# A change to a kernel

A Trainium2 kernel in raw Bass. Each change is traced through the code before it is run; then its result is given, and at the end why.

## The inputs

The reference program's inputs, by name, type and shape:

~~~text
x: float32 [6250, 128]
src: int32 [206250]
dst: int32 [206250]
L0_gnn_W1: float32 [128, 128]
L0_gnn_b1: float32 [128]
L0_gnn_W2: float32 [256, 128]
L0_gnn_b2: float32 [128]
L0_gnn_W3: float32 [128, 128]
L0_gnn_b3: float32 [128]
L1_gnn_we_dst: float32 [128]
L1_gnn_we_src: float32 [128]
L1_gnn_be: float32 []
L1_gnn_w_proj: float32 [128, 128]
L1_gnn_b_proj: float32 [128]
L1_gnn_w1: float32 [256, 128]
L1_gnn_b1: float32 [128]
L1_gnn_w2: float32 [128, 128]
L1_gnn_b2: float32 [128]
L1_gnn_gamma: float32 [128]
L1_gnn_beta: float32 [128]
~~~

## The kernel

This version passes the check below. Parts that the changes do not touch are left out, as marked.

~~~python
import concourse.bass as bass
from concourse import mybir
from contextlib import ExitStack
N = 6250
E = 206250
F = 128
T = 128
TILES = -(-E // T)
PASS = 52
PASSES = TILES // PASS
GT = 4
GROUPS = PASS // GT
SC = PASS // 2
HC = SC // 2
LD = HC
ROWS = 124
COLS = TILES // ROWS
CH = 512
CHUNKS = N // CH
SB = CH // 128
STEPS = CHUNKS + 1
BLOCKS = SB * STEPS
NP = BLOCKS * 128
LP, LR = divmod(N - CHUNKS * CH, SB)
EVEN, ODD = (STEPS + 1) // 2, STEPS // 2
RP = 125
TAB = 132
EPS = 1e-5
SLOPE = 0.01
NEG = -1.0e38
assert TILES == PASS * PASSES == ROWS * COLS and PASS == GT * GROUPS
assert CHUNKS % 2 == 0 and LP > 0 and LR > 0 and N % RP == 0
def build(nc, x, src, dst, W1, b1, W2, b2, W3, b3, we_dst, we_src, be, w_proj, b_proj,
          w1, bb1, w2, bb2, gamma, beta, out):
    fp32, bf16, i32 = mybir.dt.float32, mybir.dt.bfloat16, mybir.dt.int32
    ALU, ACT = mybir.AluOpType, mybir.ActivationFunctionType
    ds = bass.ds
    nc.disable_value_cache = True
    p_tab = nc.dram_tensor("p_tab", (NP, F), fp32, kind="Internal").ap()
    q_tab = nc.dram_tensor("q_tab", (NP, F), fp32, kind="Internal").ap()
    x1_tab = nc.dram_tensor("x1_tab", (NP, TAB), fp32, kind="Internal").ap()
    meta = nc.dram_tensor("meta", (4, TILES * T), bf16, kind="Internal").ap()
    ld_d = nc.dram_tensor("ld_d", (1, NP), fp32, kind="Internal").ap()
    den_d = nc.dram_tensor("den_d", (1, N), fp32, kind="Internal").ap()
    inv_d = nc.dram_tensor("inv_d", (1, N), fp32, kind="Internal").ap()
    cont_d = nc.dram_tensor("cont_d", (1, TILES), fp32, kind="Internal").ap()
    ctx = ExitStack()
    with ctx:
        def sb(name, shape, dt=fp32):
            return ctx.enter_context(nc.sbuf_tensor(name, shape, dt))
        def sem(name):
            return ctx.enter_context(nc.semaphore(name))
        ident, iota_n, ones = sb("ident", [128, 128]), sb("iota_n", [128, 128]), sb("ones", [128, 128])
        W1s, W2s, Wpq, W3s = sb("W1s", [128, 128]), sb("W2s", [128, 2, 128]), sb("Wpq", [128, 2, 128]), sb("W3s", [128, 128])
        wprojs, w1s, w2s = sb("wprojs", [128, 128]), sb("w1s", [128, 2, 128]), sb("w2s", [128, 128])
# ... lines 56 to 65 left out
        X = sb("X", [128, BLOCKS, TAB])
        accT = sb("accT", [128, NP])
        G = sb("G", [128, PASS, TAB])
        ZW = 21760
        Z = sb("Z", [128, ZW])
# ... lines 71 to 75 left out
        def z(shape, dt=fp32):
# ... lines 77 to 88 left out
            if len(shape) == 3:
                part = part.rearrange("p (a b c) -> p a b c", a=shape[0], b=shape[1])
            return part
        D = z([COLS, T + 2], i32)
        S0 = z([COLS, T], i32)
# ... lines 94 to 96 left out
        xTs = [z([CH]) for _ in range(2)]
        hTs = [z([CH]) for _ in range(2)]
        pqs = [z([SB, 256]) for _ in range(2)]
        top[0] = 0
        Pwin = z([PASS, 128])
        bc = z([2, PASS * T], bf16)
        SQ = [z([CH], bf16) for _ in range(3)]
        OH = [z([CH]) for _ in range(3)]
        M1 = [z([CH]) for _ in range(3)]
        S = [z([CH]) for _ in range(3)]
        STs = [z([CH]) for _ in range(3)]
        EOH = [z([GT, 128]) for _ in range(3)]
        top[0] = 0
        cacc = z([NP])
        H = cacc
        z2 = top[0]
        near = z([2, SC * T], bf16)
        SQ2 = z([HC * T], bf16)
        OH2 = [z([HC * T]) for _ in range(2)]
        EQ = [z([HC, 128]) for _ in range(2)]
        LWd = z([2, SC * SC])
        Gs = [z([128]) for _ in range(4)]
        LW = z([2, 128])
        mts = [z([3, T], bf16) for _ in range(2)]
        fw, bk, mM, low, lg = (z([T]) for _ in range(5))
        dif, exd = z([T + 1]), z([T + 1])
        top[0] = z2
        rec, Y, mn, mx, ex, ctxb, h1 = ([z([CH]) for _ in range(2)] for _ in range(7))
        outs = [z([SB, 128]) for _ in range(2)]
        inv = z([N])[0:1, :]
        dens = sb("dens", [128, N // RP])
        stg = [sb(f"stg{i}", [128, CH]) for i in range(2)]
        lrow = [EQ[p].rearrange("p a b -> p (a b)")[0:1, 0:CH] for p in range(2)]
        lprod = [EQ[p][:, SB:2 * SB, :] for p in range(2)]
        nrm = [OH2[p].rearrange("p (a b) -> p a b", a=HC)[:, 0:SB, :] for p in range(2)]
        run = sb("run", [128, 2, SC + 1])
        carry = sb("carry", [128, 1])
        evr = sb("evr", [128, 2, 2, SC])
        bank = [ctx.enter_context(nc.psum_tensor(f"bank{i}", [128, 512], fp32)) for i in range(8)]
        weights_in, x_in, lists_in, base_in, rows_in = (sem(n) for n in ("weights_in", "x_in", "lists_in", "base_in", "rows_in"))
        consts, pads, prep = sem("consts"), sem("pads"), sem("prep")
        x_st = [sem(f"x_st{i}") for i in range(2)]
        xt_tr, xt_cp, h_mm, h_ev, pq_mm, pq_ev = (sem(n) for n in ("xt_tr", "xt_cp", "h_mm", "h_ev", "pq_mm", "pq_ev"))
        pq_out = [sem(f"pq_out{i}") for i in range(2)]
        meta_out, cont_out, list_tr, list_ev = sem("meta_out"), sem("cont_out"), sem("list_tr"), sem("list_ev")
        idx_ok = sem("idx_ok")
        landed = [sem(f"landed{g}") for g in range(GROUPS)]
        win_in = [sem(f"win_in{g}") for g in range(GROUPS)]
        bc_in = [sem(f"bc_in{i}") for i in range(2)]
        dist_ok, oh_ok, x_mm, relu_ok, v_mm, scan_ok, s_tr, st_ok, eoh_ok, o_mm, acc_ok = (sem(n) for n in (
            "dist_ok", "oh_ok", "x_mm", "relu_ok", "v_mm", "scan_ok", "s_tr", "st_ok", "eoh_ok", "o_mm", "acc_ok"))
        n1_st, n1_tr, n1_add, n1_bn, stat_ok, sq_ok = (sem(n) for n in ("n1_st", "n1_tr", "n1_add", "n1_bn", "stat_ok", "sq_ok"))
        sc1_ok, nm_ok, lp_ok, ls_ok, cp_ok, n1_t2, x1t_ok, ld_mm, ldb_ok, tab_out = (sem(n) for n in (
            "sc1_ok", "nm_ok", "lp_ok", "ls_ok", "cp_ok", "n1_t2", "x1t_ok", "ld_mm", "ldb_ok", "tab_out"))
        cleared = sem("cleared")
        meta_in = [sem(f"meta_in{i}") for i in range(2)]
        rows_landed = [sem(f"rows_landed{i}") for i in range(2)]
        ld_put, lw_tr, lw_ok, near_in, lw_in = [sem(f"ld_put{i}") for i in range(2)], sem("lw_tr"), sem("lw_ok"), [sem(f"near_in{i}") for i in range(2)], [sem(f"lw_in{i}") for i in range(2)]
        sq2_a, oh2_ok, z_ld, z_mm, low_ok, lg_ok, sc_ok, last_tr, run_ok, run_tr, cr, dif_ok, exp_ok, ev_tr, ev_ok = (sem(n) for n in (
            "sq2_a", "oh2_ok", "z_ld", "z_mm", "low_ok", "lg_ok", "sc_ok", "last_tr", "run_ok", "run_tr", "cr", "dif_ok", "exp_ok", "ev_tr", "ev_ok"))
        eq_ok, gs_ok, t_mm, sum_ok = sem("eq_ok"), sem("gs_ok"), sem("t_mm"), sem("sum_ok")
        y_ok, c_mm, mm_ok, ex_ok, ctx_ok, h1_mm, h1_ok, h2_mm, h2_ok, bn_ok = (sem(n) for n in (
            "y_ok", "c_mm", "mm_ok", "ex_ok", "ctx_ok", "h1_mm", "h1_ok", "h2_mm", "h2_ok", "bn_ok"))
        aff_ok, n2_st, n2_tr, n2_add, n2_bn, stat2_ok, sq2_ok, sc2_ok, nm2_ok = (sem(n) for n in (
            "aff_ok", "n2_st", "n2_tr", "n2_add", "n2_bn", "stat2_ok", "sq2_ok", "sc2_ok", "nm2_ok"))
        den_out, den_in, inv_ok, inv_out, inv_in, rec_ok = (sem(n) for n in ("den_out", "den_in", "inv_ok", "inv_out", "inv_in", "rec_ok"))
        out_done = [sem(f"out_done{i}") for i in range(2)]
        turns = {e: sem(f"turns_{e}") for e in ("pool", "act", "dve", "dve_waits", "pe", "sp")}
        def after(eng, s, n):
            if not isinstance(n, int) or n > 0:
                eng.wait_ge(s, n)
        def settle(eng, name):
            eng.sem_inc(turns[name], 1)
        def over(eng, full, stages, width=None, tail=None):
            lag = max(k for k, _ in stages)
            first = 4
            def step(h, p, static):
                for k, f in stages:
                    if static and not 0 <= h - k <= full:
                        continue
                    f(h - k, (p - k) % 2, tail if static and h - k == full else width)
            for h in range(first):
                step(h, h % 2, True)
            assert lag <= first and full % 2 == 0
            with eng.Fori(first // 2, full // 2) as i:
                step(i * 2, 0, False)
                step(i * 2 + 1, 1, False)
            for h in range(full, full + 1 + lag):
                step(h, h % 2, True)
        def groups(eng, stages):
            def a_pass(i, upto=GROUPS):
                for g in range(upto):
                    for k, f in stages:
                        gg, ii = (g - k, i) if g >= k else (g - k + GROUPS, i - 1)
                        if isinstance(i, int) and (ii < 0 or ii >= PASSES):
                            continue
                        f(ii * GROUPS + gg, gg, ii)
            a_pass(0)
            with eng.Fori(1, PASSES) as i:
                a_pass(i)
            a_pass(PASSES, max(k for k, _ in stages))
        def bases(engine, t, n):
            _, got = nc.values_load_multi_w_load_instructions(base[0:1, ds(t, n)], engines=(engine,), min_val=0, max_val=NP - 128,
                                                             skip_runtime_bounds_check_because="a destination is a node, so below N")
            return got
        def step_of(h):
            return X[:, ds(h * SB, SB), 0:F]
        def block_of(h, b):
            return X[:, ds(h * SB + b, 1), 0:F].rearrange("p a b -> p (a b)")
        def in_order(a):
            return a.rearrange("f (q b) -> f q b", b=SB)
        def by_block(a):
            return a.rearrange("f (b q) -> f q b", b=SB)
        def used2(k, g):
            return k if g == 0 else k - 1
        def ring(g):
            return 2 if g == GROUPS - 1 else g % 2
        def stage(eng, unit, parity):
            def f(h, p, w):
                if p == parity:
                    after(eng, xt_tr, h - 1)
                    settle(eng, ("pool", "dve_waits")[parity])
                    unit.tensor_copy(stg[p][:, :].rearrange("p (b f) -> p b f", b=SB), step_of(h)).then_inc(x_st[p], 2)
            return f
        block = ctx.enter_context(nc.Block())
        @block.sync
        def _(sp):
# ... lines 224 to 231 left out
            def store_pq(h, p, w):
                sp.wait_ge(pq_ev, 2 * h + 2)
                settle(sp, "sp")
                for tab, o in ((p_tab, 0), (q_tab, 128)):
                    sp.dma_start(tab[ds(h * CH, CH), :].rearrange("(p b) f -> p b f", b=SB),
                                 pqs[p][:, :, o:o + 128]).then_inc(pq_out[p], 16)
# ... lines 238 to 251 left out
            def windows(i, g):
                at = bases(mybir.EngineType.SP, i * PASS + g * GT, GT)
                after(sp, x_mm, (i - 1) * GROUPS + g + 1)
                settle(sp, "sp")
                for j in range(GT):
                    sp.dma_start(Pwin[:, g * GT + j, :], p_tab[ds(at[j], 128), :]).then_inc(win_in[g], 16)
            def spread(i, half):
                a, b = ((0, 7), (7, GROUPS))[half]
                after(sp, scan_ok, (i - 1) * GROUPS + b)
                after(sp, dist_ok, (i - 1) * GROUPS + b)
                settle(sp, "sp")
                for k in range(2):
                    sp.dma_start(bc[:, k, a * CH:b * CH],
                                 meta[k:k + 1, ds(i * (PASS * T) + a * CH, (b - a) * CH)].broadcast_to([128, (b - a) * CH])).then_inc(bc_in[half], 16)
            def first_layer(i):
                spread(i, 0)
                for g in range(7):
                    windows(i, g)
                spread(i, 1)
                for g in range(7, GROUPS):
                    windows(i, g)
# ... lines 273 to 275 left out
            def store_tab(h, p, w):
                sp.wait_ge(cp_ok, h + 1)
                sp.wait_ge(ls_ok, h + 1)
                settle(sp, "sp")
                sp.dma_start(x1_tab[ds(h * CH, CH), :].rearrange("(p b) f -> p b f", b=SB), X[:, ds(h * SB, SB), :]).then_inc(tab_out, 16)
            def store_ld(h, p, w):
                sp.wait_ge(ldb_ok, h + 1)
                settle(sp, "sp")
                sp.dma_start(ld_d[:, ds(h * CH, CH)], lrow[p]).then_inc(ld_put[p], 16)
# ... lines 285 to 287 left out
            def load_group(i, s):
# ... lines 289 to 295 left out
                sp.dma_start(mts[s][0:SC], meta[1:4, ds(q * (SC * T), SC * T)].rearrange("k (t e) -> t k e", e=T)).then_inc(meta_in[s], 16)
                sp.dma_start(near[:, s, :], meta[0:1, ds(q * (SC * T), SC * T)].broadcast_to([128, SC * T])).then_inc(near_in[s], 16)
                for c in range(2):
                    at = bases(mybir.EngineType.SP, q * SC + c * HC, HC)
                    for j in range(HC):
                        sp.dma_start(LW[c * HC + j:c * HC + j + 1, s, :], ld_d[0:1, ds(at[j], 128)]).then_inc(lw_in[s], 16)
            for s in range(2):
                load_group(0, s)
            with sp.Fori(1, PASSES) as i:
                for s in range(2):
                    load_group(i, s)
            sp.wait_ge(sum_ok, TILES)
            sp.dma_start(den_d[:, :], cacc[127:128, 0:N]).then_inc(den_out, 16)
            sp.wait_ge(den_out, 16)
# ... lines 310 to 314 left out
            def store_out(h, p, w):
                sp.wait_ge(nm2_ok, h + 1)
                settle(sp, "sp")
                if w:
                    sp.dma_start(out[CHUNKS * CH:N - LR, :].rearrange("(p b) f -> p b f", b=SB), outs[p][0:LP]).then_inc(out_done[p], 16)
                    sp.dma_start(out[N - LR:N, :].rearrange("(p b) f -> p b f", b=LR), outs[p][LP:LP + 1, 0:LR, :]).then_inc(out_done[p], 16)
                else:
                    sp.dma_start(out[ds(h * CH, CH), :].rearrange("(p b) f -> p b f", b=SB), outs[p]).then_inc(out_done[p], 16)
# ... lines 323 to 326 left out
        def _(pool):
# ... lines 328 to 332 left out
            nc.gpsimd.memset(X[:, :, F:F + 1], 1.0).then_inc(pads, 1)
            nc.gpsimd.iota(iota_n[:, :], pattern=[[1, 128]], base=0, channel_multiplier=0, allow_small_or_imprecise_dtypes=True).then_inc(consts, 1)
            nc.gpsimd.iota(neg_p, pattern=[[0, 1]], base=0, channel_multiplier=-1, allow_small_or_imprecise_dtypes=True).then_inc(consts, 1)
            nc.gpsimd.memset(ones[:, :], 1.0).then_inc(consts, 1)
            nc.gpsimd.memset(eps[:, :], EPS).then_inc(consts, 1)
            nc.gpsimd.memset(run[:, :, :], NEG).then_inc(consts, 1)
# ... lines 339 to 345 left out
            pool.dma_start(D[0:1, 0, 1:T + 2], dst[0:T + 1].rearrange("(a n) -> a n", a=1)).then_inc(lists_in, 16)
            pool.dma_start(D[1:ROWS, 0, 0:T + 2], bass.AP(dst.tensor, T - 1, [[T, ROWS - 1], [1, T + 2]])).then_inc(lists_in, 16)
            pool.dma_start(D[0:ROWS, 1:COLS - 1, 0:T + 2], bass.AP(dst.tensor, whole - 1, [[T, ROWS], [whole, COLS - 2], [1, T + 2]])).then_inc(lists_in, 16)
            pool.dma_start(D[0:ROWS - 1, COLS - 1, 0:T + 2], bass.AP(dst.tensor, end - 1, [[T, ROWS - 1], [1, T + 2]])).then_inc(lists_in, 16)
            pool.dma_start(D[ROWS - 1:ROWS, COLS - 1, 0:E - (TILES - 1) * T + 1], dst[(TILES - 1) * T - 1:E].rearrange("(a n) -> a n", a=1)).then_inc(lists_in, 16)
            pool.dma_start(S0[0:ROWS, 0:COLS - 1, :], src[0:end].rearrange("(c p e) -> p c e", p=ROWS, e=T)).then_inc(lists_in, 16)
# ... lines 352 to 355 left out
            def indices(i, s, free):
                for f, n in free:
                    after(pool, f, n)
                settle(pool, "pool")
                nc.gpsimd.tensor_copy(idx[:, s * half:(s + 1) * half], srcT[:, ds(i * PASS + s * half, half)]).then_inc(idx_ok, 1)
            pool.wait_ge(x_in, 16 * (STEPS + 1))
            over(pool, CHUNKS, [(0, stage(pool, nc.gpsimd, 0))])
            pool.wait_ge(list_ev, 4)
            pool.wait_ge(pq_out[0], 32 * EVEN)
            pool.wait_ge(pq_out[1], 32 * ODD)
            def gather_q(i):
                indices(i, 0, [(landed[g], i * 64) for g in range(7)])
                pool.wait_ge(idx_ok, i * 2 + 1)
                for g in range(GROUPS):
                    if g == 6:
                        indices(i, 1, [(landed[u], i * 64) for u in range(7, GROUPS)] + [(landed[6], i * 64)])
                        pool.wait_ge(idx_ok, i * 2 + 2)
                    after(pool, x_mm, (i - 1) * GROUPS + g + 1)
                    settle(pool, "pool")
                    for j in range(g * GT, g * GT + GT):
                        pool.indirect_dma_start(G[:, j, 0:F], None, q_tab[:, :],
                                                bass.IndirectOffsetOnAxis(ap=idx[:, j:j + 1], axis=0)).then_inc(landed[g], 16)
# ... lines 378 to 383 left out
            def src_product(h, p, w):
                pool.wait_ge(nm_ok, h + 1)
                settle(pool, "pool")
                after(pool, ls_ok, h - 1)
                settle(pool, "pool")
                nc.gpsimd.tensor_tensor(lprod[p], nrm[p], wsrc_row[:, :].unsqueeze(1).broadcast_to([128, SB, F]), ALU.mult).then_inc(lp_ok, 1)
            pool.wait_ge(weights_in, 16 * 18)
            over(pool, CHUNKS, [(0, src_product)])
            for g in range(GROUPS):
                pool.wait_ge(landed[g], 64 * PASSES)
            pool.wait_ge(tab_out, 16 * STEPS)
            def gather_x1(i):
                for s in range(2):
                    indices(i, s, [(rows_landed[s], i * (16 * SC))])
                    pool.wait_ge(idx_ok, (i + PASSES) * 2 + s + 1)
                    for j in range(SC):
                        if j % HC == 0:
                            after(pool, gs_ok, (i - 1) * PASS + s * SC + j + HC)
                            after(pool, z_mm, i * 2 + s - 1)
                            settle(pool, "pool")
                        u = s * SC + j
                        pool.indirect_dma_start(G[:, u, :], None, x1_tab[:, :],
                                                bass.IndirectOffsetOnAxis(ap=idx[:, u:u + 1], axis=0)).then_inc(rows_landed[s], 16)
# ... lines 407 to 410 left out
        def _(act):
# ... lines 412 to 418 left out
            with nc.allow_non_contiguous_dma(reason="a few vectors"):
                for to, of in ((B1, b1), (B3, b3), (BB1, bb1), (BB2, bb2), (GAM, gamma),
                               (BET, beta), (WDST, we_dst)):
                    act.dma_start(to, of.rearrange("(n a) -> n a", a=1)).then_inc(weights_in, 16)
                act.dma_start(BE, be.rearrange("(n a) -> n a", a=1).broadcast_to([128, 1])).then_inc(weights_in, 16)
            act.wait_ge(weights_in, 16 * 18)
            act.wait_ge(consts, 7)
            def x_evac(h, p, w):
                act.wait_ge(xt_tr, h + 1)
                after(act, h_mm, h - 1)
                nc.scalar.copy(xTs[p], bank[p][:, :]).then_inc(xt_cp, 1)
            def h_evac(h, p, w):
                act.wait_ge(h_mm, h + 1)
                after(act, pq_mm, h - 1)
                nc.scalar.activation(hTs[p], bank[2 + p][:, :], ACT.Identity, bias=B1).then_inc(h_ev, 1)
            def keep_list(to, n):
                for c in range(0, COLS, 4):
                    w = min(4, COLS - c)
                    act.wait_ge(list_tr, n * COLS + c + w)
                    nc.scalar.copy(to[:, c * ROWS:(c + w) * ROWS], bank[6 + (n * 4 + c // 4) % 2][:, 0:w * ROWS]).then_inc(list_ev, 1)
# ... lines 439 to 442 left out
            def distance(k, g, i):
                act.wait_ge(bc_in[0 if g < 7 else 1], i * 32 + 32)
                after(act, oh_ok, k - 1)
                nc.scalar.activation(SQ[ring(g)], bc[:, 0, g * CH:(g + 1) * CH], ACT.Square, bias=neg_p).then_inc(dist_ok, 1)
            def one_hot(k, g, i):
                act.wait_ge(dist_ok, k + 1)
                after(act, x_mm, k - 1)
                nc.scalar.activation(OH[ring(g)], SQ[ring(g)], ACT.Relu, bias=ones[:, 0:1], scale=-1.0).then_inc(oh_ok, 1)
            def relu(k, g, i):
                act.wait_ge(x_mm, k + 1)
                after(act, v_mm, k - 1)
                nc.scalar.activation(M1[ring(g)], bank[g % 2][:, :], ACT.Relu).then_inc(relu_ok, 1)
            def evac(k, g, i):
                act.wait_ge(s_tr, k + 1)
                after(act, o_mm, k - 1)
                nc.scalar.copy(STs[ring(g)], bank[4 + g % 2][:, :]).then_inc(st_ok, 1)
            groups(act, [(0, distance), (1, relu), (0, one_hot), (4, evac)])
            act.wait_ge(acc_ok, TILES)
            def bias_relu(h, p, w):
                after(act, n1_tr, h - 1)
                settle(act, "act")
                nc.scalar.activation(by_block(stg[p][:, :]), in_order(accT[:, ds(h * CH, CH)]), ACT.Relu, bias=B3).then_inc(n1_st, 1)
# ... lines 465 to 467 left out
            def keep(h, p, w):
                act.wait_ge(nm_ok, h + 1)
                settle(act, "act")
                nc.scalar.copy(step_of(h), nrm[p]).then_inc(cp_ok, 1)
            def keep_t(h, p, w):
                act.wait_ge(n1_t2, h + 1)
                settle(act, "act")
                nc.scalar.copy(in_order(accT[:, ds(h * CH, CH)]), by_block(bank[2 + p][:, :])).then_inc(x1t_ok, 1)
            def keep_ld(h, p, w):
                act.wait_ge(ld_mm, h + 1)
                after(act, ld_put[p], (h - p) * 8)
                settle(act, "act")
                nc.scalar.activation(lrow[p], bank[4 + p][0:1, :], ACT.Identity, bias=BE[0:1, :]).then_inc(ldb_ok, 1)
            over(act, CHUNKS, [(0, keep), (0, keep_t), (1, keep_ld)])
            def near_square(q, s, c):
                i = 2 * q + c
                if c == 0:
                    act.wait_ge(near_in[s], (q - s) * 8 + 16)
                after(act, oh2_ok, i)
                nc.scalar.activation(SQ2, near[:, s, c * HC * T:(c + 1) * HC * T], ACT.Square, bias=neg_p).then_inc(sq2_a, 1)
            def near_hot(q, s, c):
                act.wait_ge(sq2_a, 2 * q + c + 1)
                after(act, z_ld, (q - 1) * SC + (c + 1) * HC)
                nc.scalar.activation(OH2[c], SQ2, ACT.Relu, bias=ones[:, 0:1], scale=-1.0).then_inc(oh2_ok, 1)
            def spread_windows(q, s):
                act.wait_ge(lw_tr, q + 1)
                after(act, z_ld, (q - 1) * SC)
                nc.scalar.copy(LWd[:, s, 0:SC * SC:SC + 1], bank[7][:, 64:64 + SC]).then_inc(lw_ok, 1)
            def weights(q, s, more):
# ... lines 497 to 508 left out
                after(act, gs_ok, (q - 1) * SC)
                nc.scalar.copy(evr[:, s], bank[7][:, 0:2 * SC].rearrange("p (a t) -> p a t", a=2)).then_inc(ev_ok, 1)
            def scale_rows(q, s, j):
                t = q * SC + j
                u = (s * SC + j) % 4
                if j == 0:
                    act.wait_ge(ev_ok, q + 1)
                after(act, t_mm, t - 3)
                nc.scalar.activation(Gs[u], G[:, s * SC + j, 1:F + 1], ACT.Copy, scale=evr[:, s, 0, j:j + 1]).then_inc(gs_ok, 1)
            def second(i, last=False):
                for s in range(2):
                    q = i * 2 + s
                    more = not (last and s == 1)
                    weights(q, s, more)
                    for j in range(SC):
                        scale_rows(q, s, j)
                        if more and j == SC // 5:
                            near_square(q + 1, 1 - s, 1)
                        if more and j == 2 * (SC // 5):
                            near_hot(q + 1, 1 - s, 1)
# ... lines 529 to 537 left out
            def spread_inv(c, p, w):
                act.wait_ge(c_mm, c + 1)
                after(act, y_ok, c - 1)
                nc.scalar.copy(rec[p][:, 0:w], bank[6 + p][:, 0:w]).then_inc(rec_ok, 1)
            def expo(c, p, w):
                act.wait_ge(mm_ok, c + 1)
                after(act, ctx_ok, c - 1)
                nc.scalar.activation(ex[p][:, 0:w], mn[p][:, 0:w], ACT.Exp).then_inc(ex_ok, 1)
            def relu1(c, p, w):
                act.wait_ge(h1_mm, c + 1)
                after(act, h2_mm, c - 1)
                nc.scalar.activation(h1[p][:, 0:w], bank[2 + p][:, 0:w], ACT.Relu, bias=BB1).then_inc(h1_ok, 1)
            def relu2(c, p, w):
                act.wait_ge(h2_mm, c + 1)
                settle(act, "act")
                nc.scalar.activation(H[:, ds(c * CH, w)], bank[4 + p][:, 0:w], ACT.Relu, bias=BB2).then_inc(h2_ok, 1)
# ... lines 554 to 557 left out
            def affine(h, p, w):
                after(act, n2_tr, h - 1)
                settle(act, "act")
                nc.scalar.activation(by_block(stg[p][:, :]), in_order(H[:, ds(h * CH, CH)]), ACT.Identity, bias=shf[:, :], scale=scl[:, :]).then_inc(n2_st, 1)
# ... lines 562 to 565 left out
        def _(pe):
            pe.wait_ge(consts, 7)
            def tr_x(h, p, w):
                pe.wait_ge(x_st[p], h - p + 2)
                after(pe, xt_cp, h - 1)
                for b in range(SB):
                    last = nc.tensor.transpose(bank[p][:, b * 128:(b + 1) * 128], stg[p][:, b * 128:(b + 1) * 128], ident[:, :])
                last.then_inc(xt_tr, 1)
            def mm_h(h, p, w):
                pe.wait_ge(xt_cp, h + 1)
                after(pe, h_ev, h - 1)
                nc.tensor.matmul(bank[2 + p][:, :], W1s[:, :], xTs[p], start=True, stop=True).then_inc(h_mm, 1)
            def mm_pq(h, p, w):
                pe.wait_ge(h_ev, h + 1)
                after(pe, pq_ev, 2 * h - 2)
                for b in range(SB):
                    last = nc.tensor.matmul(bank[4 + 2 * p + b // 2][:, b % 2 * 256:(b % 2 + 1) * 256], hTs[p][:, b * 128:(b + 1) * 128],
                                            Wpq[:, :, :].rearrange("k a n -> k (a n)"), start=True, stop=True)
                last.then_inc(pq_mm, 1)
            def tr_list(of, n, need):
                pe.wait_ge(prep, need)
                for c in range(COLS):
                    u = n * 4 + c // 4
                    if c % 4 == 0:
                        after(pe, list_ev, u - 1)
                    nc.tensor.transpose(bank[6 + u % 2][:, c % 4 * ROWS:(c % 4 + 1) * ROWS], of[0:ROWS, c, :],
                                        ident[0:ROWS, 0:ROWS]).then_inc(list_tr, 1)
            tr_list(srcF, 0, 1)
# ... lines 594 to 596 left out
            over(pe, CHUNKS, [(0, tr_x), (1, mm_h), (2, mm_pq)])
            pe.wait_ge(pq_ev, 2 * STEPS)
            tr_list(rel, 1, 3)
            tr_list(relend, 2, 6)
            def pre(k, g, i):
                pe.wait_ge(landed[g], i * 64 + 64)
                pe.wait_ge(win_in[g], i * 64 + 64)
                pe.wait_ge(oh_ok, k + 1)
                after(pe, relu_ok, used2(k, g))
                for j in range(GT):
                    o = bank[g % 2][:, j * 128:(j + 1) * 128]
                    nc.tensor.matmul(o, G[:, g * GT + j, 0:F], ident[:, :], start=True, stop=False)
                    last = nc.tensor.matmul(o, Pwin[:, g * GT + j, :], OH[ring(g)][:, j * 128:(j + 1) * 128], start=False, stop=True)
                last.then_inc(x_mm, 1)
            def mm3(k, g, i):
                pe.wait_ge(relu_ok, k + 1)
                after(pe, scan_ok, used2(k, g))
                nc.tensor.matmul(bank[2 + g % 2][:, :], W3s[:, :], M1[ring(g)], start=True, stop=True).then_inc(v_mm, 1)
            def tr_s(k, g, i):
                pe.wait_ge(scan_ok, k + 1)
                after(pe, st_ok, used2(k, g))
                for j in range(GT):
                    last = nc.tensor.transpose(bank[4 + g % 2][:, j * 128:(j + 1) * 128], S[ring(g)][:, j * 128:(j + 1) * 128], ident[:, :])
                last.then_inc(s_tr, 1)
            def pick(k, g, i):
                pe.wait_ge(st_ok, k + 1)
                pe.wait_ge(eoh_ok, k + 1)
                after(pe, acc_ok, used2(k, g) * GT)
                for j in range(GT):
                    last = nc.tensor.matmul(bank[6 + g % 2][:, j * 128:(j + 1) * 128], STs[ring(g)][:, j * 128:(j + 1) * 128],
                                            EOH[ring(g)][:, j, :], start=True, stop=True)
                last.then_inc(o_mm, 1)
            groups(pe, [(0, pre), (1, mm3), (3, tr_s), (5, pick)])
            def tr_1(h, p, w):
                pe.wait_ge(n1_st, h + 1)
                after(pe, n1_add, h - 1)
                for b in range(SB):
                    last = nc.tensor.transpose(bank[p][:, b * 128:(b + 1) * 128], stg[p][:, b * 128:(b + 1) * 128], ident[:, :])
                last.then_inc(n1_tr, 1)
            over(pe, CHUNKS, [(0, tr_1)])
            def tr_2(h, p, w):
                pe.wait_ge(nm_ok, h + 1)
                after(pe, x1t_ok, h - 1)
                for b in range(SB):
                    last = nc.tensor.transpose(bank[2 + p][:, b * 128:(b + 1) * 128], nrm[p][:, b, :], ident[:, :])
                last.then_inc(n1_t2, 1)
            def mm_ld(h, p, w):
                pe.wait_ge(x1t_ok, h + 1)
                after(pe, ldb_ok, h - 1)
                settle(pe, "pe")
                nc.tensor.matmul(bank[4 + p][0:1, :], WDST, accT[:, ds(h * CH, CH)], start=True, stop=True).then_inc(ld_mm, 1)
            over(pe, CHUNKS, [(0, tr_2), (1, mm_ld)])
            def tr_windows(q, s):
                pe.wait_ge(lw_in[s], (q - s) * (8 * SC) + 16 * SC)
                after(pe, lw_ok, q)
                settle(pe, "pe")
                nc.tensor.transpose(bank[7][:, 64:64 + SC], LW[0:SC, s, :], ident[0:SC, 0:SC]).then_inc(lw_tr, 1)
            def dst_logit(q, s, j):
                if j == 0:
                    pe.wait_ge(lw_ok, q + 1)
                    after(pe, dif_ok, q - 1)
                if j % HC == 0:
                    pe.wait_ge(oh2_ok, 2 * q + j // HC + 1)
                nc.tensor.matmul(bank[4 + s][0:SC, 0:T], LWd[:, s, j * SC:(j + 1) * SC], OH2[j // HC][:, j % HC * T:(j % HC + 1) * T],
                                 start=(j == 0), stop=False).then_inc(z_ld, 1)
            def softmax_mm(i, s, more):
                q = i * 2 + s
                pe.wait_ge(rows_landed[s], (i + 1) * (16 * SC))
                nc.tensor.matmul(bank[4 + s][0:SC, 0:T], G[:, s * SC:(s + 1) * SC, F + 1], ident[:, :], start=False, stop=True).then_inc(z_mm, 1)
                pe.wait_ge(sc_ok, 3 * q + 1)
                after(pe, run_ok, 2 * q)
                settle(pe, "pe")
                nc.tensor.matmul(bank[6][0:1, 0:SC], fw[0:SC, T - 1:T], ident[0:SC, 0:SC], start=True, stop=True).then_inc(last_tr, 1)
                pe.wait_ge(run_ok, 2 * q + 2)
                after(pe, cr, 3 * q)
                settle(pe, "pe")
                nc.tensor.matmul(bank[6][0:SC, 64:65], run[0:1, s, 0:SC], ones[0:1, 0:1], start=True, stop=True).then_inc(run_tr, 1)
                if more:
                    tr_windows(q + 1, 1 - s)
                pe.wait_ge(exp_ok, q + 1)
                after(pe, ev_ok, q)
                settle(pe, "pe")
                nc.tensor.transpose(bank[7][:, 0:SC], exd[0:SC, 0:T], ident[0:SC, 0:SC])
                nc.tensor.matmul(bank[7][:, SC:2 * SC], exd[0:SC, T:T + 1].broadcast_to([SC, 128]), ident[0:SC, 0:SC],
                                 start=True, stop=True).then_inc(ev_tr, 1)
            def sums(q, s, j):
                t = q * SC + j
                u = (s * SC + j) % 4
                pe.wait_ge(gs_ok, t + 1)
                if j % HC == 0:
                    pe.wait_ge(eq_ok, 2 * q + j // HC + 1)
                after(pe, sum_ok, t - 3)
                nc.tensor.matmul(bank[u][:, 0:128], Gs[u], EQ[j // HC][:, j % HC, :], start=True, stop=True).then_inc(t_mm, 1)
            def second(i, last=False):
                for s in range(2):
                    q = i * 2 + s
                    more = not (last and s == 1)
                    softmax_mm(i, s, more)
                    if more:
                        for j in range(3):
                            dst_logit(q + 1, 1 - s, j)
                    for j in range(SC):
                        sums(q, s, j)
                        if more and j >= 3:
                            dst_logit(q + 1, 1 - s, j)
            tr_windows(0, 0)
            for j in range(SC):
                dst_logit(0, 0, j)
            second(0)
            with pe.Fori(1, PASSES - 1) as i:
                second(i)
            second(PASSES - 1, last=True)
            def mm_c(c, p, w):
                after(pe, y_ok, c - 1)
                after(pe, rec_ok, c - 1)
                nc.tensor.matmul(bank[p][:, 0:w], wprojs[:, :], cacc[:, ds(c * CH, w)], start=True, stop=True)
                nc.tensor.matmul(bank[6 + p][:, 0:w], ones[0:1, :], inv[:, ds(c * CH, w)], start=True, stop=True).then_inc(c_mm, 1)
            def mm_h1(c, p, w):
                pe.wait_ge(ctx_ok, c + 1)
                after(pe, h1_ok, c - 1)
                nc.tensor.matmul(bank[2 + p][:, 0:w], w1s[:, 0, :], ctxb[p][:, 0:w], start=True, stop=False)
                nc.tensor.matmul(bank[2 + p][:, 0:w], w1s[:, 1, :], accT[:, ds(c * CH, w)], start=False, stop=True).then_inc(h1_mm, 1)
            def mm_h2(c, p, w):
                pe.wait_ge(h1_ok, c + 1)
                after(pe, h2_ok, c - 1)
                nc.tensor.matmul(bank[4 + p][:, 0:w], w2s[:, :], h1[p][:, 0:w], start=True, stop=True).then_inc(h2_mm, 1)
            pe.wait_ge(sum_ok, TILES)
            pe.wait_ge(inv_in, 16)
            over(pe, CHUNKS, [(0, mm_c), (2, mm_h1), (3, mm_h2)], width=CH, tail=N - CHUNKS * CH)
            def tr_3(h, p, w):
                pe.wait_ge(n2_st, h + 1)
                after(pe, n2_add, h - 1)
                for b in range(SB):
                    last = nc.tensor.transpose(bank[p][:, b * 128:(b + 1) * 128], stg[p][:, b * 128:(b + 1) * 128], ident[:, :])
                last.then_inc(n2_tr, 1)
            over(pe, CHUNKS, [(0, tr_3)])
        @block.vector
        def _(dve):
            v = nc.vector
            done = [0]
            def chain(ins):
                done[0] += 1
                ins.then_inc(turns["dve"], 1)
                dve.wait_ge(turns["dve"], done[0])
            R = slice(0, ROWS)
# ... lines 742 to 748 left out
            def ev_pq(h, p, w):
                dve.wait_ge(pq_mm, h + 1)
                after(dve, pq_out[p], (h - p) * 16)
                for c in range(2):
                    v.tensor_tensor(pqs[p][:, 2 * c:2 * c + 2, :], bank[4 + 2 * p + c][:, :].rearrange("p (b n) -> p b n", b=2),
                                    brow[:, :, :].rearrange("p a n -> p (a n)").unsqueeze(1).broadcast_to([128, 2, 256]), ALU.add).then_inc(pq_ev, 1)
            dve.wait_ge(x_in, 16 * (STEPS + 1))
            over(dve, CHUNKS, [(0, stage(dve, v, 1)), (3, ev_pq)])
            here, before, next_ = D[R, :, 1:T + 1], D[R, :, 0:T], D[R, :, 2:T + 2]
            v.tensor_tensor(rel[R], here, D[R, :, 1:2].broadcast_to([ROWS, COLS, T]), ALU.subtract).then_inc(prep, 1)
            chain(v.tensor_tensor(flag[R], here, before, ALU.not_equal))
            dve.wait_ge(prep, 3)
            v.tensor_copy(metaS[R, 0], rel[R])
            v.tensor_scalar(metaS[R, 3], rel[R], 0.0, NEG, ALU.not_equal, ALU.mult)
            chain(v.tensor_scalar(metaS[R, 1], flag[R], NEG, None, ALU.mult))
            chain(v.tensor_scalar(contS[R, :], rel[R, :, T - 1:T].rearrange("p c e -> p (c e)"), 0.0, None, ALU.not_equal))
            v.scalar_tensor_tensor(out=contS[R, :], in0=contS[R, :], scalar=NEG, in1=metaS[R, 1, :, 0:1].rearrange("p c e -> p (c e)"),
                                   op0=ALU.mult, op1=ALU.add).then_inc(prep, 1)
            chain(v.tensor_tensor(flag[R], next_, here, ALU.not_equal))
            v.tensor_scalar(metaS[R, 2], flag[R], NEG, None, ALU.mult).then_inc(prep, 1)
            chain(v.scalar_tensor_tensor(out=relend[R], in0=rel[R], scalar=1.0, in1=flag[R], op0=ALU.add, op1=ALU.mult))
            chain(v.tensor_scalar(relend[R], relend[R], -1.0, None, ALU.add))
            v.engine_nop().then_inc(prep, 2)
            dve.wait_ge(list_ev, 12)
# ... lines 773 to 776 left out
            def scan(k, g, i):
                dve.wait_ge(v_mm, k + 1)
                after(dve, s_tr, k - 1)
                after(dve, scan_ok, k)
                first = isinstance(k, int) and k == 0
                v.tensor_tensor_scan(out=S[ring(g)], data0=bc[:, 1, g * CH:(g + 1) * CH], data1=bank[2 + g % 2][:, :],
                                     initial=NEG if first else S[ring((g - 1) % GROUPS)][:, CH - 1:CH], op0=ALU.add, op1=ALU.max).then_inc(scan_ok, 1)
            def ends(k, g, i):
                after(dve, o_mm, k - 1)
                v.tensor_tensor(EOH[ring(g)], iota_n[:, :].unsqueeze(1).broadcast_to([128, GT, 128]),
                                endT[:, ds(k * GT, GT)].unsqueeze(2).broadcast_to([128, GT, 128]), ALU.is_equal).then_inc(eoh_ok, 1)
            def add_up(j):
                def f(k, g, i):
                    if j == 0:
                        at[0] = bases(mybir.EngineType.DVE, k * GT, GT)
                    win = accT[:, ds(at[0][j], 128)]
                    if j == 0:
                        dve.wait_ge(o_mm, k + 1)
                    after(dve, acc_ok, k * GT + j)
                    v.tensor_tensor(win, win, bank[6 + g % 2][:, j * 128:(j + 1) * 128], ALU.add).then_inc(acc_ok, 1)
                return f
            groups(dve, [(6, add_up(0)), (2, scan), (6, add_up(1)), (4, ends), (6, add_up(2)), (6, add_up(3))])
            def add_to_x(sem_tr, sem_add):
                def f(h, p, w):
                    dve.wait_ge(sem_tr, h + 1)
                    xs = step_of(h)
                    v.tensor_tensor(xs, xs, bank[p][:, :].rearrange("p (b f) -> p b f", b=SB), ALU.add).then_inc(sem_add, 1)
                return f
            def row_stats(sem_add, sem_bn):
                def f(h, p, w):
                    dve.wait_ge(sem_add, h + 1)
                    settle(dve, "dve_waits")
                    for b in range(SB):
                        v.bn_stats(stats[:, ds(h * SB + b, 1), :].rearrange("p a b -> p (a b)"), block_of(h, b)).then_inc(sem_bn, 1)
                return f
            def moments(sem_bn, ready):
                dve.wait_ge(sem_bn, BLOCKS)
                me, ve, mo, vo = (stats[:, :, k] for k in (1, 2, 4, 5))
                chain(v.tensor_tensor(tmp[:, :], me, mo, ALU.subtract))
                chain(v.tensor_tensor(mean[:, :], me, mo, ALU.add))
                chain(v.tensor_tensor(var[:, :], ve, vo, ALU.add))
                chain(v.tensor_tensor(tmp[:, :], tmp[:, :], tmp[:, :], ALU.mult))
                chain(v.tensor_scalar(mean[:, :], mean[:, :], 0.5, None, ALU.mult))
                chain(v.tensor_scalar(tmp[:, :], tmp[:, :], 0.25, None, ALU.mult))
                v.scalar_tensor_tensor(out=var[:, :], in0=var[:, :], scalar=1.0 / F, in1=tmp[:, :], op0=ALU.mult, op1=ALU.add).then_inc(ready, 1)
            def scales(sq):
                dve.wait_ge(sq, 1)
                chain(v.reciprocal(rstd[:, :], tmp[:, :]))
                chain(v.scalar_tensor_tensor(out=nmr[:, :], in0=mean[:, :], scalar=-1.0, in1=rstd[:, :], op0=ALU.mult, op1=ALU.mult))
            dve.wait_ge(x_in, 16 * (STEPS + 1))
            over(dve, CHUNKS, [(0, add_to_x(n1_tr, n1_add)), (1, row_stats(n1_add, n1_bn))])
            moments(n1_bn, stat_ok)
            scales(sq_ok)
            def scale_step(done, scaled):
                def f(h, p, w):
                    after(dve, done, h - 1)
                    v.tensor_tensor(stg[p][:, :].rearrange("p (b f) -> p b f", b=SB), step_of(h),
                                    rstd[:, ds(h * SB, SB)].unsqueeze(2).broadcast_to([128, SB, F]), ALU.mult).then_inc(scaled, 1)
                return f
            def shifted(p, h, to):
                return v.tensor_tensor(to, stg[p][:, :].rearrange("p (b f) -> p b f", b=SB),
                                       nmr[:, ds(h * SB, SB)].unsqueeze(2).broadcast_to([128, SB, F]), ALU.add)
            def shift_step(h, p, w):
                dve.wait_ge(sc1_ok, h + 1)
                after(dve, cp_ok, h - 1)
                after(dve, n1_t2, h - 1)
                after(dve, lp_ok, h - 1)
                shifted(p, h, nrm[p]).then_inc(nm_ok, 1)
            def src_logit(h, p, w):
                dve.wait_ge(lp_ok, h + 1)
                v.tensor_reduce(out=X[:, ds(h * SB, SB), F + 1:F + 2].rearrange("p a b -> p (a b)"), in_=lprod[p],
                                axis=mybir.AxisListType.X, op=ALU.add).then_inc(ls_ok, 1)
            over(dve, CHUNKS, [(0, scale_step(nm_ok, sc1_ok)), (1, shift_step), (3, src_logit)])
            def softmax(i, s):
                q = i * 2 + s
                logits = bank[4 + s][0:SC, 0:T]
                starts, finishes, others = (mts[s][0:SC, k, :] for k in range(3))
                dve.wait_ge(low_ok, q + 1)
                after(dve, dif_ok, q)
                v.tensor_tensor(lg[0:SC, :], logits, low[0:SC, :], ALU.max).then_inc(lg_ok, 1)
                dve.wait_ge(lg_ok, q + 1)
                dve.wait_ge(meta_in[s], i * 16 + 16)
                after(dve, last_tr, q)
                v.tensor_tensor_scan(out=fw[0:SC, :], data0=starts, data1=lg[0:SC, :], initial=NEG, op0=ALU.add, op1=ALU.max).then_inc(sc_ok, 1)
                v.tensor_tensor_scan(out=bk[0:SC, ::-1], data0=finishes[:, ::-1], data1=lg[0:SC, ::-1], initial=NEG, op0=ALU.add, op1=ALU.max).then_inc(sc_ok, 1)
                after(dve, run_tr, q - 1)
                v.tensor_copy(run[0:1, s, 0:1], run[0:1, 1 - s, SC:SC + 1]).then_inc(run_ok, 1)
                dve.wait_ge(last_tr, q + 1)
                dve.wait_ge(run_ok, 2 * q + 1)
                v.tensor_tensor_scan(out=run[0:1, s, 1:SC + 1], data0=cont[:, ds(q * SC, SC)], data1=bank[6][0:1, 0:SC],
                                     initial=run[0:1, s, 0:1], op0=ALU.add, op1=ALU.max).then_inc(run_ok, 1)
                dve.wait_ge(sc_ok, 3 * q + 2)
                v.tensor_tensor(mM[0:SC, :], fw[0:SC, :], bk[0:SC, :], ALU.max).then_inc(sc_ok, 1)
                dve.wait_ge(run_tr, q + 1)
                v.tensor_tensor(carry[0:SC, :], bank[6][0:SC, 64:65], starts[:, 0:1], ALU.add).then_inc(cr, 1)
                dve.wait_ge(cr, 3 * q + 1)
                dve.wait_ge(sc_ok, 3 * q + 3)
                v.scalar_tensor_tensor(out=mM[0:SC, :], in0=others, scalar=carry[0:SC, :], in1=mM[0:SC, :], op0=ALU.add, op1=ALU.max).then_inc(cr, 1)
                dve.wait_ge(cr, 3 * q + 2)
                after(dve, exp_ok, q)
                v.tensor_tensor(dif[0:SC, T:T + 1], carry[0:SC, :], mM[0:SC, 0:1], ALU.subtract).then_inc(cr, 1)
                dve.wait_ge(cr, 3 * q + 3)
                v.tensor_tensor(dif[0:SC, 0:T], lg[0:SC, :], mM[0:SC, :], ALU.subtract).then_inc(dif_ok, 1)
            def columns(q, c):
                after(dve, t_mm, (q - 1) * SC + (c + 1) * HC)
                v.tensor_tensor(EQ[c], iota_n[:, :].unsqueeze(1).broadcast_to([128, HC, 128]),
                                relT[:, ds(q * SC + c * HC, HC)].unsqueeze(2).broadcast_to([128, HC, 128]), ALU.is_equal).then_inc(eq_ok, 1)
            def sum_up(q, s, j, at):
                t = q * SC + j
                win = cacc[:, ds(at[j % LD], 128)]
                dve.wait_ge(t_mm, t + 1)
                after(dve, sum_ok, t)
                v.scalar_tensor_tensor(out=win, in0=win, scalar=evr[:, s, 1, j:j + 1], in1=bank[(s * SC + j) % 4][:, 0:128],
                                       op0=ALU.mult, op1=ALU.add).then_inc(sum_ok, 1)
            def second(i):
                for s in range(2):
                    q = i * 2 + s
                    softmax(i, s)
                    columns(q, 0)
                    for j in range(SC):
                        if j % LD == 0:
                            here = bases(mybir.EngineType.DVE, q * SC + j, LD)
                        sum_up(q, s, j, here)
                        if j == 1:
                            columns(q, 1)
            dve.wait_ge(ls_ok, STEPS)
            dve.wait_ge(cleared, 2)
            second(0)
            with dve.Fori(1, PASSES) as i:
                second(i)
            def ratio(c, p, w):
                dve.wait_ge(c_mm, c + 1)
                dve.wait_ge(rec_ok, c + 1)
                after(dve, mm_ok, c - 1)
                v.tensor_tensor(Y[p][:, 0:w], bank[p][:, 0:w], rec[p][:, 0:w], ALU.mult).then_inc(y_ok, 1)
            def signs(c, p, w):
                dve.wait_ge(y_ok, c + 1)
                after(dve, ctx_ok, c - 1)
                v.tensor_scalar(mx[p][:, 0:w], Y[p][:, 0:w], 0.0, None, ALU.max)
                v.tensor_scalar(mn[p][:, 0:w], Y[p][:, 0:w], 0.0, None, ALU.min).then_inc(mm_ok, 1)
            def elu(c, p, w):
                dve.wait_ge(ex_ok, c + 1)
                dve.wait_ge(mm_ok, c + 1)
                after(dve, h1_mm, c - 1)
                v.scalar_tensor_tensor(out=ctxb[p][:, 0:w], in0=ex[p][:, 0:w], scalar=-1.0, in1=mx[p][:, 0:w], op0=ALU.add, op1=ALU.add).then_inc(ctx_ok, 1)
            def col_stats(c, p, w):
                dve.wait_ge(h2_ok, c + 1)
                settle(dve, "dve_waits")
                v.bn_stats(bnst[:, ds(c, 1), :].rearrange("p a b -> p (a b)"), H[:, ds(c * CH, w)]).then_inc(bn_ok, 1)
            dve.wait_ge(den_in, 16)
            v.reciprocal(dens[0:RP, :], dens[0:RP, :]).then_inc(inv_ok, 1)
            over(dve, CHUNKS, [(0, ratio), (0, signs), (1, elu), (4, col_stats)], width=CH, tail=N - CHUNKS * CH)
            dve.wait_ge(bn_ok, CHUNKS + 1)
            v.bn_aggr(bnmv[:, :], bnst[:, :, :].rearrange("p a b -> p (a b)")).then_inc(aff_ok, 2)
            dve.wait_ge(aff_ok, 3)
            v.reciprocal(scl[:, :], scl[:, :]).then_inc(aff_ok, 1)
            dve.wait_ge(aff_ok, 4)
            v.tensor_tensor(scl[:, :], scl[:, :], GAM, ALU.mult).then_inc(aff_ok, 1)
            dve.wait_ge(aff_ok, 5)
            v.scalar_tensor_tensor(out=shf[:, :], in0=bnmv[:, 0:1], scalar=-1.0, in1=scl[:, :], op0=ALU.mult, op1=ALU.mult).then_inc(aff_ok, 1)
            dve.wait_ge(aff_ok, 6)
            v.tensor_tensor(shf[:, :], shf[:, :], BET, ALU.add).then_inc(aff_ok, 1)
            over(dve, CHUNKS, [(0, add_to_x(n2_tr, n2_add)), (1, row_stats(n2_add, n2_bn))])
            moments(n2_bn, stat2_ok)
            scales(sq2_ok)
            def finish(h, p, w):
                dve.wait_ge(sc2_ok, h + 1)
                after(dve, out_done[p], (h - p) * 8)
                shifted(p, h, outs[p]).then_inc(nm2_ok, 1)
            over(dve, CHUNKS, [(0, scale_step(nm2_ok, sc2_ok)), (1, finish)])
_INS = ['x', 'src', 'dst', 'L0_gnn_W1', 'L0_gnn_b1', 'L0_gnn_W2', 'L0_gnn_b2', 'L0_gnn_W3', 'L0_gnn_b3',
        'L1_gnn_we_dst', 'L1_gnn_we_src', 'L1_gnn_be', 'L1_gnn_w_proj', 'L1_gnn_b_proj', 'L1_gnn_w1', 'L1_gnn_b1',
        'L1_gnn_w2', 'L1_gnn_b2', 'L1_gnn_gamma', 'L1_gnn_beta']
def kernel(**inputs):
# ... lines 951 to 956 left out
    for name in _INS:
        a = _np.ascontiguousarray(inputs[name])
        arrays[f"in_{name}"] = a
        args.append(nc.dram_tensor(f"in_{name}", a.shape, _mybir.dt.from_np(a.dtype), kind="ExternalInput").ap())
    args.append(nc.dram_tensor("out_0", (N, F), _mybir.dt.float32, kind="ExternalOutput").ap())
    build(nc, *args)
    r = _run(nc, [arrays], core_ids=[0])
    return r.results[0]["out_0"]
~~~

## The check

Each version is built for the chip and then run in the instruction-level simulator with its race detector on. The run must end, and the outputs must be finite and agree with the reference within bounds. A version can fail by a data race, a semaphore race, a deadlock, NaN or inf, wrong values, a read of memory that it has not written, or a refusal by the build. The simulator fills memory that was never written with NaN and refuses most reads of bytes that still belong to an earlier tile.

## Change 1, to the kernel above

~~~diff
--- before.py
+++ after.py
@@ -133,6 +133,7 @@
         carry = sb("carry", [128, 1])
         evr = sb("evr", [128, 2, 2, SC])
         bank = [ctx.enter_context(nc.psum_tensor(f"bank{i}", [128, 512], fp32)) for i in range(8)]
+        iota_p = bank[7][:, 256:384]
         weights_in, x_in, lists_in, base_in, rows_in = (sem(n) for n in ("weights_in", "x_in", "lists_in", "base_in", "rows_in"))
         consts, pads, prep = sem("consts"), sem("pads"), sem("prep")
         x_st = [sem(f"x_st{i}") for i in range(2)]
@@ -879,7 +880,7 @@
                 v.tensor_tensor(dif[0:SC, 0:T], lg[0:SC, :], mM[0:SC, :], ALU.subtract).then_inc(dif_ok, 1)
             def columns(q, c):
                 after(dve, t_mm, (q - 1) * SC + (c + 1) * HC)
-                v.tensor_tensor(EQ[c], iota_n[:, :].unsqueeze(1).broadcast_to([128, HC, 128]),
+                v.tensor_tensor(EQ[c], iota_p.unsqueeze(1).broadcast_to([128, HC, 128]),
                                 relT[:, ds(q * SC + c * HC, HC)].unsqueeze(2).broadcast_to([128, HC, 128]), ALU.is_equal).then_inc(eq_ok, 1)
             def sum_up(q, s, j, at):
                 t = q * SC + j
@@ -899,6 +900,7 @@
                         sum_up(q, s, j, here)
                         if j == 1:
                             columns(q, 1)
+            chain(v.tensor_copy(iota_p, iota_n[:, :]))
             dve.wait_ge(ls_ok, STEPS)
             dve.wait_ge(cleared, 2)
             second(0)
~~~

### Trace

1. The hunks, in order.
 - Hunk 1 names `iota_p = bank[7][:, 256:384]`: 128 fp32 columns, bytes 1024 to 1535 of bank 7, all 128 partitions.
 - Hunk 2 makes `columns` take in0 from `iota_p` instead of SBUF `iota_n`; output `EQ[c]`, in1 `relT` and semaphore `eq_ok` stay.
 - Hunk 3 adds `chain(v.tensor_copy(iota_p, iota_n[:, :]))` on DVE before `dve.wait_ge(ls_ok, STEPS)`, touching `turns["dve"]`.

2. Constants: TILES = 1612, PASSES = 31, PASS = 52, SC = 26, HC = 13, GROUPS = 13. One `columns` call writes 13*128 = 1664 elements per partition.

3. Is the new operand legal? DVE may read PSUM, and only one tensor input lies there (`relT` is in the other operand, used by `is_equal` into SBUF). The copy writes fp32, a 4-byte type. The shape [128, 128] with unsqueeze and broadcast to [128, 13, 128] matches the old one. Legal.

4. Does the added `chain` disturb the count? `done[0]` rises at build time and each call increments `turns["dve"]` once. It stands outside any `Fori`, and later `moments` and `scales` calls take the next numbers. `settle` on DVE uses `turns_dve_waits`, another semaphore. The count stays exact, and the wait also orders the copy before the first `columns`.

5. Do the bytes survive? Bank 7 users in the second phase are `bank[7][:, 64:64 + SC]` (columns 64 to 89) and `bank[7][:, 0:SC]` plus `bank[7][:, SC:2 * SC]` (0 to 51). None reaches 256. The `start=True` matmul clears written bits over the bank, not data. Earlier `pick` used all of bank 7, but its readers `add_up` precede the copy on DVE, and every pick has completed through `o_mm`. After the second phase, `mm_c` overwrites bank 7, but `columns` is finished by then because PE waits `sum_ok` at TILES. The values remain 0..127.

6. Bytes are disjoint, but are the accesses to the bank ordered? The Trainium skill's PSUM page says two engines touching one bank and one 32-partition quadrant together collide even at disjoint columns, reads included. So every PE write and ACT read of bank 7 must be ordered against `columns`.

7. Trip q = 0. DVE ends `softmax` with `dif ... .then_inc(dif_ok, 1)` and at once issues `columns(0, 0)`; its wait `after(dve, t_mm, (q - 1) * SC + (c + 1) * HC)` is for -13, so none. At 1664 elements, one PSUM operand in fp32, it runs at one element per cycle, about 1.7 us or more.

8. Meanwhile PE waits `pe.wait_ge(exp_ok, q + 1)` and then issues `nc.tensor.transpose(bank[7][:, 0:SC], exd[0:SC, 0:T], ...)` and the broadcast matmul into columns 26 to 51. The producer of `exp_ok` is in the left-out part of `weights`; `dif_ok` is the input's readiness by its name. Its exponent is over 129 columns, a few hundred ns on ACT. Does any line make PE wait for `eq_ok` before that? `eq_ok` appears only in `sums`, `pe.wait_ge(eq_ok, 2 * q + j // HC + 1)`, which comes after the bank 7 writes. So the PE write lands in an interval where DVE is reading bank 7, over all four quadrants.

9. The ACT side: `nc.scalar.copy(evr[:, s], bank[7][:, 0:2 * SC]...)` waits for `gs_ok` on the printed line. For q = 0 that wait vanishes. Nothing printed on it names `eq_ok`, so ACT also can read bank 7 beside `columns(0, 0)`.

10. Other pairs. `tr_windows(q + 1, 1 - s)` waits `lw_in` and `lw_ok` only, so it can fall beside `columns(q, 0)` as well. For a middle trip, q = 30, `columns(30, 0)` waits `t_mm` 29*26 + 13 = 767, an earlier event that says nothing of the bank 7 writes of q = 30. The last trip, q = 61, has no `tr_windows` but keeps the `exd` writes. `columns(q, 1)` comes after `sum_up` j = 1, which needs `t_mm` at q*26 + 2 and so follows `gs_ok` and `ev_ok`. That orders it behind this q's `exd` writes and evacuation.

11. Did the old code share banks this way? `columns` read SBUF only, and bank 7's PE writes and ACT reads are tied by `lw_tr`, `lw_ok`, `ev_tr`, `ev_ok`. The DVE reader is the new party.

12. Weighing: values, counts and legality hold. The unordered DVE read of bank 7 against PE's `exd` transpose occurs from q = 0, with timing that makes a real overlap nearly unavoidable. The forecast is a race report in the form of a PSUM bank conflict; wrong values would only be its consequence.

Verdict before the run: it fails with a data race (chance of passing: 6 in 100).

### Result

The version failed with a data race.

~~~text
PsumBankConflict: PSUM bank conflict (core 0): PE WRITE(bank7) and the earlier DVE WRITE(bank7) both use PSUM bank 7, partitions 0-31, and nothing orders them: the earlier instruction is DVE instruction #2580 and engine PE is only synchronized with DVE instructions through #2579.
Prior Instruction I-12170 : DVE TensorCopy out=[dt.float32@bank7_set+256:[[512, 128], [1, 128]]] in=[dt.float32@iota_n_set:[[128, 128], [1, 128]]]  update:S[turns_dve]++1
Current Instruction I-7152 :  PE Matmult out=[dt.float32@bank7_set+64:[[512, 128], [1, 26]]] in=[dt.float32@ident_set:[[128, 26], [1, 26]], dt.float32@Z_set+19336:[[21760, 26], [1, 128]]] start_tensor_calc=True stop_tensor_calc=True is_transpose=True tile_size=(32, 128) tile_position=(0, 0)  update:S[lw_tr]++1
~~~

## Why change 1 failed

Another version passed the same check. Against the failing version:

~~~diff
--- before.py
+++ after.py
@@ -133,7 +133,10 @@
         carry = sb("carry", [128, 1])
         evr = sb("evr", [128, 2, 2, SC])
         bank = [ctx.enter_context(nc.psum_tensor(f"bank{i}", [128, 512], fp32)) for i in range(8)]
-        iota_p = bank[7][:, 256:384]
+        iota_p = bank[3][:, 0:128]
+        def sum_bank(s, j):
+            u = s * HC + j // 2
+            return bank[u % 2][:, j % 2 * 128:(j % 2 + 1) * 128]
         weights_in, x_in, lists_in, base_in, rows_in = (sem(n) for n in ("weights_in", "x_in", "lists_in", "base_in", "rows_in"))
         consts, pads, prep = sem("consts"), sem("pads"), sem("prep")
         x_st = [sem(f"x_st{i}") for i in range(2)]
@@ -155,7 +158,7 @@
         ld_put, lw_tr, lw_ok, near_in, lw_in = [sem(f"ld_put{i}") for i in range(2)], sem("lw_tr"), sem("lw_ok"), [sem(f"near_in{i}") for i in range(2)], [sem(f"lw_in{i}") for i in range(2)]
         sq2_a, oh2_ok, z_ld, z_mm, low_ok, lg_ok, sc_ok, last_tr, run_ok, run_tr, cr, dif_ok, exp_ok, ev_tr, ev_ok = (sem(n) for n in (
             "sq2_a", "oh2_ok", "z_ld", "z_mm", "low_ok", "lg_ok", "sc_ok", "last_tr", "run_ok", "run_tr", "cr", "dif_ok", "exp_ok", "ev_tr", "ev_ok"))
-        eq_ok, gs_ok, t_mm, sum_ok = sem("eq_ok"), sem("gs_ok"), sem("t_mm"), sem("sum_ok")
+        eq_ok, gs_ok, t_mm, sum_ok, iota_ok = sem("eq_ok"), sem("gs_ok"), sem("t_mm"), sem("sum_ok"), sem("iota_ok")
         y_ok, c_mm, mm_ok, ex_ok, ctx_ok, h1_mm, h1_ok, h2_mm, h2_ok, bn_ok = (sem(n) for n in (
             "y_ok", "c_mm", "mm_ok", "ex_ok", "ctx_ok", "h1_mm", "h1_ok", "h2_mm", "h2_ok", "bn_ok"))
         aff_ok, n2_st, n2_tr, n2_add, n2_bn, stat2_ok, sq2_ok, sc2_ok, nm2_ok = (sem(n) for n in (
@@ -683,11 +686,12 @@
             def sums(q, s, j):
                 t = q * SC + j
                 u = (s * SC + j) % 4
+                if j % 2 == 0:
+                    after(pe, sum_ok, t - 2)
                 pe.wait_ge(gs_ok, t + 1)
                 if j % HC == 0:
                     pe.wait_ge(eq_ok, 2 * q + j // HC + 1)
-                after(pe, sum_ok, t - 3)
-                nc.tensor.matmul(bank[u][:, 0:128], Gs[u], EQ[j // HC][:, j % HC, :], start=True, stop=True).then_inc(t_mm, 1)
+                nc.tensor.matmul(sum_bank(s, j), Gs[u], EQ[j // HC][:, j % HC, :], start=True, stop=True).then_inc(t_mm, 1)
             def second(i, last=False):
                 for s in range(2):
                     q = i * 2 + s
@@ -700,6 +704,8 @@
                         sums(q, s, j)
                         if more and j >= 3:
                             dst_logit(q + 1, 1 - s, j)
+            pe.wait_ge(x1t_ok, STEPS)
+            nc.tensor.matmul(iota_p, ones[0:1, :], iota_n[0:1, :], start=True, stop=True).then_inc(iota_ok, 1)
             tr_windows(0, 0)
             for j in range(SC):
                 dst_logit(0, 0, j)
@@ -885,9 +891,10 @@
             def sum_up(q, s, j, at):
                 t = q * SC + j
                 win = cacc[:, ds(at[j % LD], 128)]
-                dve.wait_ge(t_mm, t + 1)
+                if j % 2 == 0:
+                    dve.wait_ge(t_mm, t + 2)
                 after(dve, sum_ok, t)
-                v.scalar_tensor_tensor(out=win, in0=win, scalar=evr[:, s, 1, j:j + 1], in1=bank[(s * SC + j) % 4][:, 0:128],
+                v.scalar_tensor_tensor(out=win, in0=win, scalar=evr[:, s, 1, j:j + 1], in1=sum_bank(s, j),
                                        op0=ALU.mult, op1=ALU.add).then_inc(sum_ok, 1)
             def second(i):
                 for s in range(2):
@@ -900,9 +907,9 @@
                         sum_up(q, s, j, here)
                         if j == 1:
                             columns(q, 1)
-            chain(v.tensor_copy(iota_p, iota_n[:, :]))
             dve.wait_ge(ls_ok, STEPS)
             dve.wait_ge(cleared, 2)
+            dve.wait_ge(iota_ok, 1)
             second(0)
             with dve.Fori(1, PASSES) as i:
                 second(i)
~~~

The added `chain(v.tensor_copy(iota_p, iota_n[:, :]))` writes bank 7, columns 256 to 383, on DVE. PE's `tr_windows(0, 0)` then writes columns 64 to 89 of the same bank. That transpose waits for `lw_in[0]` at 16 * 26 = 416; its `after(pe, lw_ok, q)` vanishes at q = 0. `chain` increments `turns["dve"]`, for which only DVE waits. The message has PE synchronized through DVE #2579, the instruction before the copy (likely the last `src_logit`), while the copy is #2580.

The rule is in the message and in the Trainium skill's PSUM page: two engines on one bank and quadrant must be ordered, disjoint columns included.

The repair is a cure. `iota_p` moves to bank 3, PE fills it after `pe.wait_ge(x1t_ok, STEPS)`, and DVE waits for `iota_ok`. `sum_bank` packs the sums into banks 0 and 1, so after that fill bank 3 has no further PE writer until `mm_h1`, after `sum_ok` reaches TILES. Since a pair shares a bank, PE waits for `sum_ok` at t - 2 on even j, and DVE for `t_mm` at t + 2.

On a chip, accesses at the same time raise an error and can lose data. The reported pair likely falls apart in time, because DMAs lie between; the later `columns` reads beside PE's bank 7 writes are the likelier harm (not run).

The trace in hindsight. The forecast was right. Step 6 decided it with the bank and quadrant rule, but the trace reached the bank by another pair than the one reported. Step 6 tests accesses only "against `columns`" and omits the copy, itself a DVE write to bank 7. Step 5 orders the copy only against the earlier `pick` and `add_up`, and step 10 takes up `tr_windows(q + 1, 1 - s)` but not `tr_windows(0, 0)`. Step 12 names the `exd` transpose against the `columns` read as the conflict; that pair is unordered on the printed lines, but it is not the reported one: the copy against `tr_windows(0, 0)` comes earlier. Step 8 rested on the left-out producer of `exp_ok`. The `columns` overlap of steps 7 to 10 stays not run; the passing version does not have it, because `columns` reads bank 3 there.

To carry over. When a constant is placed in spare columns of a PSUM bank that other engines use, check its one-time fill as well as its later reads against every other engine's access to that bank, starting with the prologue calls whose `after` waits vanish at zero.
